# A change to a kernel

A Trainium2 kernel in raw Bass. Each change is traced through the code before it is run; then its result is given, and at the end why.

## The inputs

From the reference program:

~~~python
kernel_name = 'mk_adaln_d2_jaxref_r8_31ac50'
~~~

The reference program's inputs, by name, type and shape:

~~~text
L0_attn_q: float32 [8, 256, 128]
L0_attn_W_query: float32 [16, 128, 8]
L0_attn_W_key: float32 [16, 128, 8]
L0_attn_W_val: float32 [16, 128, 8]
L0_attn_W_out: float32 [16, 8, 128]
L0_ffn_gate_w: float32 [32, 128]
L0_ffn_expert_gate: float32 [32, 64, 128]
L0_ffn_expert_up: float32 [32, 64, 128]
L0_ffn_expert_down: float32 [32, 128, 64]
L0_ffn_shared_gate_w: float32 [64, 128]
L0_ffn_shared_up_w: float32 [64, 128]
L0_ffn_shared_down_w: float32 [128, 64]
L0_c: float32 [8, 128]
L0_wmod: float32 [128, 768]
L1_attn_Wqkv: float32 [128, 384]
L1_attn_bqkv: float32 [384]
L1_attn_Wln: float32 [128, 128]
L1_attn_bln: float32 [128]
L1_ffn_gamma_x: float32 [128]
L1_ffn_gamma_slot: float32 [128]
L1_ffn_slot_embeds: float32 [8, 64, 128]
L1_ffn_w1: float32 [128, 512]
L1_ffn_w2: float32 [512, 128]
L1_c: float32 [8, 128]
L1_wmod: float32 [128, 768]
~~~

## The kernel

This version passes the check below. Parts that the changes do not touch are left out, as marked.

~~~python
import itertools
from contextlib import ExitStack
import numpy as np
import concourse.bass as bass
from concourse import mybir
F32 = mybir.dt.float32
F32R = mybir.dt.float32r
ALU = mybir.AluOpType
ACT = mybir.ActivationFunctionType
AX = mybir.AxisListType
P = 128
B, S, D = 8, 256, 128
TB = S // P
TILES = B * TB
H, DK = 16, 8
HB = 4
HG = H // HB
STACK = HB * DK
M_ROW = 3 * STACK
DEEP = 3
MAXES = 2 * 2 * HB
QUAD = P // HB
E, I = 32, 64
EP = E // 2
NP = EP + 1
TOPK, GROUPS, TOPG = 8, 8, 4
# ... lines 27 to 32 stand in the diff
HC = HID // P
LN_EPS = 1e-5
ATTN_SCALE = float(1.0 / np.sqrt(DK))
L0A, L0F, L1A, L1F = range(4)
def row_constants():
    rows = np.zeros((P, HB, HG), np.float32)
    for g, i in itertools.product(range(HG), range(HB)):
# ... lines 40 to 42 left out
def norm_vector_stats(nc, dve, s, name, x_tiles, N, n):
    for t, x in enumerate(x_tiles):
        nc.vector.bn_stats(N["stats"][:, t, :], x).then_inc(s[name + "_stats"], 1)
    nc.vector.drain()
    for t in range(len(x_tiles)):
        nc.vector.bn_aggr(N["mv"][:, t, :], N["stats"][:, t, :]).then_inc(s[name + "_mv"], 1)
def norm_pool_rstd(nc, pool, s, name, k, T, N, n):
    pool.wait_ge(s[name + "_mv"], k * n)
    nc.gpsimd.tensor_tensor(N["veps"][:, 0:k], N["mv"][:, 0:k, 1], T["eps"][:, 0:k], ALU.add).then_inc(s[name + "_veps"], 1)
    pool.wait_ge(s[name + "_veps"], n)
    nc.gpsimd.tensor_tensor(N["rstd"][:, 0:k], N["veps"][:, 0:k], T["neg_half"][:, 0:k], ALU.pow).then_inc(s[name + "_rstd"], 1)
def norm_vector_apply(nc, dve, s, name, x_tiles, N, n):
    dve.wait_ge(s[name + "_rstd"], n)
    for t, x in enumerate(x_tiles):
        nc.vector.tensor_scalar(N["h0"][:, t, :], x, N["mv"][:, t, 0:1], N["rstd"][:, t:t + 1],
                                ALU.subtract, ALU.mult).then_inc(s[name + "_h0"], 1)
NORM_SEMS = ["stats", "mv", "veps", "rstd", "h0"]
def network(nc, A, out):
    with ExitStack() as ctx:
        def sb(name, shape, dt=F32):
            return ctx.enter_context(nc.sbuf_tensor(name, shape, dt))
        def sems(prefix, names, own=ctx):
            made = {n: nc.alloc_semaphore(f"{prefix}_{n}") for n in names}
            own.callback(nc.all_engine_barrier)
            own.callback(nc.clear_and_free_semaphores, list(made.values()))
            return made
        T = {}
        T["x"] = sb("x", [P, TILES, D])
        T["ident"] = sb("ident", [P, P])
        T["ones"] = sb("ones", [P, P])
        T["ones_r"] = sb("ones_r", [P, P], F32R)
        T["mod"] = sb("mod", [P, 4, 3, B])
        T["neg_half"] = sb("neg_half", [P, 8])
        T["half"] = sb("half", [P, 8])
# ... lines 77 to 85 left out
        T["gate_t"] = sb("gate_t", [P, E])
# ... lines 87 to 105 left out
        T["gb"] = sb("gb", [P, B, D])
        loads = sems("load", ["w2", "wo", "weights", "rows", "gates0", "gates1", "gates2"] + [f"part{i}" for i in range(6)])
# ... lines 108 to 120 stand in the diff
        T["gxr"] = sb("gxr", [P, D])
        mod_rows = nc.dram_tensor("mod_rows", (2 * B, D), F32, kind="Internal").ap()
        with ExitStack() as own:
            shapes = {"a": [P, 2, 512], "b": [P, 2, 512], "c": [P, 2, 512], "y": [P, 512], "o": [P, 512]}
            banks = {n: own.enter_context(nc.psum_tensor("t_" + n, shape, F32)) for n, shape in shapes.items()}
            T["wka"] = sb("wka", [P, B, 2 * D])
            T["sg"] = sb("sg", [P, 2, N2])
# ... lines 128 to 131 left out
            linear = linear_attention(nc, T, gate_rows, banks, own, sems)
            slot = slots(nc, T, out, loads, banks, own, sems)
            linear.slots, slot.linear = slot, linear
            experts(nc, T, A, loads, mod_rows, banks, own, sems, linear, slot)
class Stage:
    pass
def need(eng, sem, n):
    if not isinstance(n, int) or n > 0:
# ... lines 140 to 145 stand in the diff
            return own.enter_context(nc.sbuf_tensor("a_" + name, shape, dt))
        N, h0 = T["norm"], T["norm"]["h0"]
        ht = tmp("ht", [P, 2, S])
        ht_hi = tmp("ht_hi", [P, S], F32R)
        ht_lo = tmp("ht_lo", [P, S], F32R)
        qk_hi = tmp("qk_hi", [P, 2, S], F32R)
        qk_lo = tmp("qk_lo", [P, 2, S], F32R)
        qs, kblk, vaug, nm = T["qs"], T["kblk"], T["vaug"], T["nm"]
# ... lines 154 to 170 left out
        slot = tmp("slot", [P, SC, D])
        w1 = tmp("w1", [P, HID])
# ... lines 173 to 178 stand in the diff
        sn = tmp("sn", [P, SC])
        snm = tmp("snm", [P, SC])
        sr = tmp("sr", [P, SC])
        ring = [own.enter_context(nc.psum_tensor(f"a_ring{i}", [P, 2, S], F32)) for i in range(2)]
        st = [own.enter_context(nc.psum_tensor(f"a_st{i}", [P, 2, S], F32)) for i in range(2)]
        u = own.enter_context(nc.psum_tensor("a_u", [P, 2, S], F32))
        qk = own.enter_context(nc.psum_tensor("a_qk", [P, 2, S], F32))
        ma = own.enter_context(nc.psum_tensor("a_ma", [P, 512], F32))
        mb = own.enter_context(nc.psum_tensor("a_mb", [P, 512], F32))
        LATER = ["hi", "lo", "sq", "ss", "sn", "snm", "sr", "slot_n", "slot_ps", "se_t", "w1_hi", "w1_lo", "se_hi", "se_lo",
                 "mean0", "mean", "centred", "wo_b", "bvc", "mod_rows", "wv_ps", "wvt", "wvl_ps", "wvl"]
        FIRST = ["c", "x0", "x1", "x", "wmod_a", "wmod", "wqk", "wv", "rows", "const", "ident0", "vinit", "zero0", "qs0", "cs", "whi", "wlo",
                 "mod_a_ps", "mod_a", "mod_ps", "mod", "gate", "sgn", "size", "mag", "gates", "g_ps", "g_rows", "ones"]
        s = sems("a", ["w_" + n for n in LATER] + ["p_" + n for n in FIRST] + [c + "_" + n for c in "bnf" for n in NORM_SEMS] +
                 ["ht_ps", "ht", "ht_hi", "ht_lo", "v_ps", "v", "qk_ps", "qk_hi", "qk_lo", "stack", "stack2", "max",
# ... lines 194 to 199 stand in the diff
        STACKED, STACKED2 = 9 * 16, 6 * 16
        LAG = HALF + 3
# ... lines 202 to 234 left out
        with nc.Block() as block:
            @block.gpsimd
            def _(pool):
                def low(b, par):
                    pool.wait_ge(s["ht_hi"], b + 1)
                    nc.gpsimd.tensor_tensor(ht_lo[:, :], ht[:, par, :], ht_hi[:, :].bitcast(F32), ALU.subtract).then_inc(s["ht_lo"], 1)
                def window(b, par, inner=False):
                    front, back, tail, nxt, nxt2 = parts(b, inner)
                    if 2 <= b < 8:
                        for r in range(2):
                            w, hi, lo = expert_weights(b - 2, r)
                            pool.wait_ge(later["hi"], 2 * (b - 2) + r + 1)
                            nc.gpsimd.tensor_tensor(lo, w, hi.bitcast(F32), ALU.subtract).then_inc(later["lo"], 1)
# ... lines 248 to 253 stand in the diff
                        nc.gpsimd.tensor_tensor(T["wo_b"][:, :, :], T["wo_b"][:, :, :], T["wo"][:, :].unsqueeze(1).to_broadcast([P, B, D]),
                                                ALU.mult).then_inc(later["wo_b"], 1)
                    if b == 6:
                        pool.wait_ge(later["w1_hi"], 1)
                        nc.gpsimd.tensor_tensor(T["w1_lo"][:, :], w1[:, :], T["w1_hi"][:, :].bitcast(F32), ALU.subtract
# ... lines 259 to 261 left out
                nc.gpsimd.memset(T["half"][:, :], 0.5).then_inc(first["const"], 1)
                nc.gpsimd.memset(T["ident"][:, :], 0.0).then_inc(first["ident0"], 1)
# ... lines 264 to 272 left out
                nc.gpsimd.memset(nm[:, :, :], 0.0).then_inc(s["zero"], 1)
# ... lines 274 to 281 left out
                low(1, 1)
                nc.gpsimd.memset(kblk[2][0:M_ROW, :, :, :].bitcast(F32), 0.0).then_inc(s["zero"], 1)
# ... lines 284 to 290 stand in the diff
                    rows = gate_rows[B * site:B * (site + 1), :].rearrange("(a b) d -> a b d", a=1)
                    sp.dma_start(dst[:, :, :], rows.to_broadcast([P, B, D])).then_inc(loads[f"gates{i}"], 16)
                def expert_load(i):
# ... lines 294 to 298 left out
                    sp.dma_start(raw[i % 2][:, 0:(rows.stop - rows.start) * P].rearrange("p (e n) -> p e n", n=P), src).then_inc(loads[f"part{i}"], 16)
# ... lines 300 to 345 left out
            def _(dve):
# ... lines 347 to 358 left out
                def output(b, t):
# ... lines 360 to 363 left out
                    nc.vector.tensor_tensor(o[:, t, :, :], ut[:, :, 0:DK], rec[:, t, :].unsqueeze(2).to_broadcast([P, H, DK]),
                                            ALU.mult).then_inc(s["o"], 1)
                def negate(b, half):
                    dve.wait_ge(s["max"], 16 * b + HALF * (half + 1))
                    need(dve, s["mt_ps"], 2 * b + half)
                    g = slice(2 * half, 2 * half + 2)
                    m = mx[:, :, g, :].rearrange("p t g i -> p t (g i)")
                    hi, lo = (nm[:, :, M_ROW + l:M_ROW + MAXES:2] for l in range(2))
                    nc.vector.tensor_scalar(hi.bitcast(F32R), m, -1.0, None, ALU.mult).then_inc(s["nm_hi"], 1)
                    dve.wait_ge(s["nm_hi"], 2 * b + half + 1)
                    nc.vector.scalar_tensor_tensor(lo.bitcast(F32R), m, -1.0, hi, ALU.mult, ALU.subtract).then_inc(s["nm"], 1)
                def residual(b):
# ... lines 376 to 381 stand in the diff
                        nc.vector.tensor_tensor(slot_sq[:, :, :], slot[:, :, :], slot[:, :, :], ALU.mult).then_inc(later["sq"], 1)
                        dve.wait_ge(later["sq"], 1)
                        nc.vector.tensor_reduce(ss[:, :], slot_sq[:, :, :], AX.X, ALU.add).then_inc(later["ss"], 1)
                    if n == 2:
                        for w, m in ((T["wqkv"], wmean), (bqkv, bmean)):
                            nc.vector.tensor_reduce(m[:, 0, :], w[:, 0:2 * D].rearrange("p (j d) -> p j d", j=2), AX.X, ALU.add).then_inc(later["mean0"], 1)
                        dve.wait_ge(later["mean0"], 2)
                        for m in (wmean, bmean):
                            nc.vector.tensor_scalar(m[:, 1, :], m[:, 0, :], 1.0 / D, None, ALU.mult).then_inc(later["mean"], 1)
# ... lines 391 to 398 left out
                    if n == 4:
# ... lines 400 to 404 left out
                        nc.vector.tensor_tensor(slot[:, :, :], slot[:, :, :], sr[:, :].unsqueeze(2).to_broadcast([P, SC, D]),
                                                ALU.mult).then_inc(later["slot_n"], 1)
                    if n == 8:
                        dve.wait_ge(later["slot_ps"], 1)
                        nc.vector.tensor_scalar(se_t[:, :], ring[1][:, :, :].rearrange("p a n -> p (a n)"), T["gs"][:, 0:1], None,
                                                ALU.mult).then_inc(later["se_t"], 1)
# ... lines 411 to 413 left out
                        nc.vector.tensor_tensor(T["se_lo"][:, :], se_t[:, :], T["se_hi"][:, :].bitcast(F32), ALU.subtract).then_inc(later["se_lo"], 1)
                def window(b, par, inner=False):
                    front, back, tail, nxt, nxt2 = parts(b, inner)
# ... lines 417 to 430 stand in the diff
                        if front and k in (7, 15):
                            negate(b, k // HALF)
# ... lines 433 to 444 left out
                        if nxt2 and k == 8:
                            norm_vector_stats(nc, dve, s, "n", tiles(b + 2), N, b + 2)
# ... lines 447 to 452 stand in the diff
                            late(16 * (b - B) + k)
                nc.vector.memset(kblk[0][0:M_ROW, 2:4, :, :].bitcast(F32), 0.0).then_inc(first["zero0"], 1)
                nc.vector.memset(qs[0][M_ROW:P, :, :].bitcast(F32), 0.0).then_inc(first["qs0"], 1)
                dve.wait_ge(first["x0"], 16)
                norm_vector_stats(nc, dve, s, "b", tiles(0), N, 1)
                dve.wait_ge(first["whi"], 1)
# ... lines 459 to 467 stand in the diff
                norm_vector_stats(nc, dve, s, "n", tiles(1), N, 1)
                low(0)
                dve.wait_ge(s["ht_ps"], 1)
                norm_vector_apply(nc, dve, s, "n", tiles(1), N, 1)
                dve.wait_ge(first["mod_ps"], 1)
                mod_ps = ring[0][:, 0, 0:12 * B].rearrange("p (a k b) -> p a k b", a=4, k=3)
                nc.vector.tensor_copy(gate[:, :, :], mod_ps[:, :, 2, :]).then_inc(first["gate"], 1)
                nc.vector.tensor_scalar(sgn[:, :, :], mod_ps[:, :, 2, :], 0.0, 2.0, ALU.is_ge, ALU.mult).then_inc(first["sgn"], 1)
                dve.wait_ge(first["gate"], 1)
                nc.vector.scalar_tensor_tensor(size[:, :, :], gate[:, :, :], -1.0, gate[:, :, :], ALU.mult, ALU.max).then_inc(first["size"], 1)
                nc.vector.tensor_copy(T["mod"][:, L0F:, 0, :], mod_ps[:, L0F:, 0, :]).then_inc(first["mod"], 1)
                dve.wait_ge(first["size"], 1)
                nc.vector.tensor_scalar(mag[:, :, :], size[:, :, :], 0.25, None, ALU.max).then_inc(first["mag"], 1)
                nc.vector.tensor_scalar(T["mod"][:, L0F:, 1, :], mod_ps[:, L0F:, 1, :], 1.0, None, ALU.add).then_inc(first["mod"], 1)
# ... lines 482 to 488 left out
            def _(act):
                def modulated(b, par):
# ... lines 491 to 495 left out
                    nc.scalar.activation(ht[:, par, :], ma[:, 0:S], ACT.Identity, scale=T["mod"][:, L0A, 1, at(b)],
                                         bias=T["mod"][:, L0A, 0, at(b)]).then_inc(s["ht"], 1)
# ... lines 498 to 508 left out
                def exponentials(b, k):
# ... lines 510 to 513 left out
                    nc.scalar.activation(pt[:, g % 2, nt, 2 * ip:2 * ip + 2, :], st[k % 2][:, :, :], ACT.Exp,
                                         scale=ATTN_SCALE).then_inc(s["pt"], 1)
# ... lines 516 to 520 left out
                def high_weights(i, r):
                    w, hi, lo = expert_weights(i, r)
# ... lines 523 to 528 left out
                def window(b, par, inner=False):
                    front, back, tail, nxt, nxt2 = parts(b, inner)
                    for k in range(16):
# ... lines 532 to 537 left out
                        if tail and k == 8:
                            act.wait_ge(s["ot_ps"], b - 1)
                            need(act, s["xo"], b - 2)
                            nc.scalar.activation(ots[:, :], mb[:, 0:S], ACT.Copy).then_inc(s["ots"], 1)
# ... lines 542 to 546 left out
                            modulated(b + 2, par)
                        if back and k < LAG:
# ... lines 549 to 554 stand in the diff
                            nc.scalar.activation(T["bq"][:, :], ring[0][:, 0, D:D + 1], ACT.Copy).then_inc(later["wvt"], 1)
                            act.wait_ge(loads["rows"], 16)
                            nc.scalar.activation(T["g_rows"][0:2 * B, :], ring[0][0:2 * B, 1, D:2 * D], ACT.Copy).then_inc(later["mod_rows"], 1)
                        if b == B and k == 14:
                            act.wait_ge(later["wvl_ps"], 1)
                            nc.scalar.activation(T["wvl"][:, :], ring[0][:, 1, 0:D], ACT.Copy).then_inc(later["wvl"], 1)
                            nc.scalar.activation(T["rows8"][:, :, :], qk[0:B, :, :].rearrange("p a n -> p (a n)")[:, 0:3 * D]
                                                 .rearrange("p (j d) -> p j d", j=3), ACT.Copy).then_inc(later["wvl"], 1)
# ... lines 563 to 584 left out
            def _(pe):
# ... lines 586 to 592 left out
                        last = nc.tensor.transpose(ma[:, t * P:(t + 1) * P], h0[:, t, :], T["ident"][:, :])
# ... lines 594 to 614 left out
                def scores(b, k, par):
                    g, qt, ip = STEPS[k]
                    if k == 0:
                        pe.wait_ge(s["stack"], STACKED * (b + 1))
                        if b == 0:
                            pe.wait_ge(first["g_rows"], 1)
                            pe.wait_ge(first["mod"], 2)
# ... lines 622 to 625 left out
                    nc.tensor.matmul(ring[k % 2][:, :, :], qs[b % DEEP][0:M_ROW, g, qt * P:(qt + 1) * P],
                                     kblk[b % DEEP][0:M_ROW, 2 * ip:2 * ip + 2, g, :],
                                     start=True, stop=True).then_inc(s["s_ps"], 1)
                def maxima(b, half, nxt2):
                    pe.wait_ge(s["nm"], 2 * b + half + 1)
                    if half == 0:
                        pe.wait_ge(s["v"], b + 1)
                    elif nxt2:
# ... lines 634 to 639 stand in the diff
                def shifted(b, k, par):
                    g, nt, ip = STEPS[k]
                    if k % HALF == 0:
                        pe.wait_ge(s["mt"], 2 * b + k // HALF + 1)
                    if b < DEEP and k == 0:
                        pe.wait_ge(s["rows"], b + 1)
                        pe.wait_ge(first["qs0"], DEEP)
# ... lines 647 to 650 left out
                    last.then_inc(s["st_ps"], 1)
                def products(b, g, par):
                    pe.wait_ge(s["pt"], 16 * b + HB * (g + 1))
                    half = g // 2
# ... lines 655 to 669 left out
                        last = nc.tensor.transpose(mb[:, half * P:(half + 1) * P], us[:, half, t * P:(t + 1) * P], T["ident"][:, :])
# ... lines 671 to 674 left out
                        last = nc.tensor.transpose(mb[:, t * P:(t + 1) * P], o[:, t, :, :].rearrange("p h k -> p (h k)"), T["ident"][:, :])
# ... lines 676 to 687 left out
                            last = nc.tensor.transpose(ring[1][:, k // 2, (k % 2) * P:(k % 2 + 1) * P], slot[:, k, :], T["ident"][:, :])
# ... lines 689 to 693 left out
                        nc.tensor.transpose(ring[0][0:2 * B, 1, D:2 * D], T["mod"][:, L1F, 0:2, :].rearrange("p a b -> p (a b)"),
                                            T["ident"][:, :])
# ... lines 696 to 704 left out
                def window(b, par, inner=False):
                    front, back, tail, nxt, nxt2 = parts(b, inner)
                    for k in range(16):
# ... lines 708 to 727 left out
                        if isinstance(b, int) and b == 1 and k == 15:
                            pe.wait_ge(later["wo_b"], 1)
                        if tail and k == 10:
# ... lines 731 to 736 stand in the diff
                            late(16 * (b - B) + k)
                def modulation(k, dst):
# ... lines 739 to 748 left out
                for k in range(2, 12):
                    last = modulation(k, ring[0][:, 0, k * B:(k + 1) * B])
# ... lines 751 to 753 left out
                nc.tensor.transpose(st[0][0:4 * B, 0, 0:D], T["gates"][:, :, :].rearrange("p a b -> p (a b)"), T["ident"][:, :]).then_inc(first["g_ps"], 1)
                windows(window)
# ... lines 756 to 777 stand in the diff
    tmax = tmp("tmax", [P, NT])
    inv = tmp("inv", [P, NT])
    cw = tmp("cw", [P, NT, E])
    c2 = tmp("c2", [P, NT, 2, E])
    ct2 = tmp("ct2", [P, 2, N2], F32R)
# ... lines 783 to 789 left out
    s = sems("e", [c + "_" + n for c in "nf" for n in NORM_SEMS] +
# ... lines 791 to 805 left out
    with nc.Block() as block:
# ... lines 807 to 842 left out
        def _(dve):
            def tokens(n):
                return [T["x"][:, NT * n + t, :] for t in range(NT)]
            def route(n, p):
# ... lines 847 to 883 stand in the diff
                    dve.wait_ge(s["rest"], NT * (n + 1))
                    nc.vector.scalar_tensor_tensor(w[:, :, :].rearrange("p t e -> p (t e)"), rest[:, :, :].rearrange("p t e -> p (t e)"), 0.0,
                                                   masked[:, :, :].rearrange("p t e -> p (t e)"), ALU.is_lt, ALU.mult).then_inc(s["w"], 1)
                if p == 13:
                    dve.wait_ge(s["w"], n + 1)
                    nc.vector.tensor_reduce(total[:, :], w[:, :, :], AX.X, ALU.add).then_inc(s["total"], 1)
# ... lines 890 to 894 left out
                    nc.vector.tensor_tensor(cw[:, :, :], w[:, :, :], inv[:, :].unsqueeze(2).to_broadcast([P, NT, E]),
                                            ALU.mult).then_inc(s["cw"], 1)
# ... lines 897 to 906 left out
            def weigh(n):
# ... lines 908 to 910 left out
                if p < EP:
                    dve.wait_ge(s["wb"], EP * q + p + 1)
                    nc.vector.tensor_tensor(aw[:, n % AW, :], su[:, n % SU, :], w_ps[p % 2][:, :], ALU.mult).then_inc(s["aw"], 1)
                else:
                    nc.vector.tensor_copy(aw[:, n % AW, :], su[:, n % SU, :]).then_inc(s["aw"], 1)
            def residual(q):
                dve.wait_ge(s["o"], q + 1)
                xq = T["x"][:, NT * q:NT * (q + 1), :].rearrange("p a d -> p (a d)")
# ... lines 919 to 935 stand in the diff
                if q + 1 < STEPS:
                    route(q + 1, spot(q, p))
# ... lines 938 to 944 stand in the diff
                if n == PAIRS:
# ... lines 946 to 954 left out
        @block.scalar
# ... lines 956 to 971 stand in the diff
                    act.wait_ge(s["ct_ps"], n + 1)
                    nc.scalar.activation(ct2[0:2 * E, n % 2, :], o_ps[0:2 * E, :], ACT.Copy).then_inc(s["ct"], 1)
# ... lines 974 to 977 left out
            def high(n):
                act.wait_ge(s["aw"], n + 1)
                need(act, s["down"], n - HL + 1)
                nc.scalar.activation(aw_hi[:, n % HL, :], aw[:, n % AW, :], ACT.Copy).then_inc(s["aw_hi"], 1)
            def gate(q):
                act.wait_ge(s["down"], NP * (q + 1))
                need(act, s["o"], q)
# ... lines 985 to 996 stand in the diff
                q, p = divmod(n, NP)
                if q + 1 < STEPS:
                    route(q + 1, spot(q, p))
# ... lines 1000 to 1012 left out
        def _(pe):
            def route(n, p):
                if p == 5:
                    need(pe, s["n_h0"], NT * n)
                    need(pe, s["o_free"], n - 1)
                    for t in range(NT):
# ... lines 1019 to 1041 stand in the diff
                    nc.tensor.matmul(d, T["gu_hi"][:, j, p, :], x_hi, start=True, stop=False)
                    nc.tensor.matmul(d, T["gu_hi"][:, j, p, :], x_lo, start=False, stop=False)
                    nc.tensor.matmul(d, T["gu_lo"][:, j, p, :], x_hi, start=False, stop=True).then_inc(s[done], 1)
            def weights(n):
# ... lines 1046 to 1051 left out
            def down(n):
# ... lines 1053 to 1056 left out
                y, hi, lo = y_ps[:, :], aw_hi[:, n % HL, :], aw_lo[:, n % HL, :]
                nc.tensor.matmul(y, T["down_hi"][:, p, :], hi, start=(p == 0), stop=False)
                nc.tensor.matmul(y, T["down_lo"][:, p, :], hi, start=False, stop=False)
                nc.tensor.matmul(y, T["down_hi"][:, p, :], lo, start=False, stop=(p == EP)).then_inc(s["down"], 1)
            def output(q):
                pe.wait_ge(s["yts"], SB * (q + 1))
                need(pe, s["ct"], min(q + 2, STEPS))
# ... lines 1064 to 1078 stand in the diff
                for m in down_at(n):
                    down(m)
                if q + 1 < STEPS:
                    route(q + 1, spot(q, p))
# ... lines 1083 to 1093 left out
def linear_attention(nc, T, gate_rows, banks, own, sems):
    def tmp(name, shape, dt=F32):
        return own.enter_context(nc.sbuf_tensor("l_" + name, shape, dt))
    L = Stage()
    NT = TB * SB
    STEPS = B // SB
    LOW = 32
    N, h0 = T["norm"], T["norm"]["h0"]
# ... lines 1102 to 1104 left out
    bias = tmp("bias", [P, 3, D], F32R)
    pick0 = tmp("pick0", [P, B, P])
    pick = tmp("pick", [P, B, P], F32R)
    ht = tmp("ht", [P, N2])
# ... lines 1109 to 1139 left out
    def tokens(q):
# ... lines 1141 to 1143 left out
    def ht_ps(q):
# ... lines 1145 to 1161 left out
        nc.gpsimd.tensor_tensor(knr[:, :], kn[:, :], T["half"][:, 0:SB], ALU.pow).then_inc(s["knr"], 1)
    def pool_queries(pool, q):
        pool.wait_ge(s["n2"], q + 1)
        nc.gpsimd.tensor_tensor(nq[:, :], n2[:, :], T["half"][:, 0:NT], ALU.pow).then_inc(s["nq"], 1)
# ... lines 1166 to 1186 left out
        nc.vector.tensor_copy(bias[0:B, :, :], rows8[:, :, :]).then_inc(s["bias"], 1)
        dve.wait_ge(s["bias"], 1)
        nc.vector.tensor_tensor(bias[LOW:LOW + B, :, :], rows8[:, :, :], bias[0:B, :, :].bitcast(F32), ALU.subtract).then_inc(s["bias"], 1)
# ... lines 1190 to 1293 left out
    def scalar_front(act, q):
        act.wait_ge(s["ht_ps"], q + 1)
        need(act, s["ka"], q)
        for k in range(SB):
            b = SB * q + k
            nc.scalar.activation(ht[:, k * S:(k + 1) * S], ht_ps(q)[:, k * S:(k + 1) * S], ACT.Identity,
                                 scale=T["mod"][:, L1A, 1, b:b + 1], bias=T["mod"][:, L1A, 0, b:b + 1]).then_inc(s["ht"], 1)
# ... lines 1301 to 1312 left out
    def scalar_apply(act, q):
        act.wait_ge(s["nmr"], q - 1)
        act.wait_ge(s["ht_ps"], q)
        for t, x in enumerate(tokens(q)):
            nc.scalar.activation(h0[:, t, :], x, ACT.Identity, scale=N["rstd"][:, t:t + 1],
                                 bias=nmr[:, t:t + 1]).then_inc(s["n_h0"], 1)
# ... lines 1319 to 1341 left out
            last = nc.tensor.transpose(ht_ps(q)[:, t * P:(t + 1) * P], h0[:, t, :], T["ident"][:, :])
# ... lines 1343 to 1420 left out
def slots(nc, T, out, loads, banks, own, sems):
    def tmp(name, shape, dt=F32):
        return own.enter_context(nc.sbuf_tensor("s_" + name, shape, dt))
    Z = Stage()
    N, h0 = T["norm"], T["norm"]["h0"]
    ht = tmp("ht", [P, TB, D])
# ... lines 1427 to 1447 left out
    pa, pc, mb, ma = banks["a"], banks["c"], banks["y"], banks["o"]
# ... lines 1449 to 1474 left out
        nc.gpsimd.tensor_tensor(norm[:, :], ssum[:, :], T["half"][:, 0:TB], ALU.pow).then_inc(s["norm"], 1)
# ... lines 1476 to 1515 left out
        nc.vector.tensor_scalar(norm_m[:, :], norm[:, :], 1e-12, float(D) ** -0.5, ALU.max, ALU.mult).then_inc(s["nm"], 1)
# ... lines 1517 to 1534 left out
            nc.vector.tensor_scalar(d_tok[:, t, :], T["ident"][:, :], m_tok[:, t:t + 1], -1.0,
                                    ALU.mult, ALU.mult).then_inc(s["d"], 1)
        dve.wait_ge(s["m_slot"], b + 1)
        for k in range(SC):
            nc.vector.tensor_scalar(d_slot[:, k, :], T["ident"][:, :], m_slot[:, k:k + 1], -1.0,
                                    ALU.mult, ALU.mult).then_inc(s["d"], 1)
# ... lines 1541 to 1621 left out
            last = nc.tensor.transpose(ma[:, S + t * P:S + (t + 1) * P], xns[par][:, t, 0:D], T["ident"][:, :])
# ... lines 1623 to 1631 left out
        last = exact(pa[:, t, :], (xnt_hi[:, cols], xnt_lo[:, cols]), (T["se_hi"][:, :], T["se_lo"][:, :]), True)
# ... lines 1633 to 1691 left out
                    last = nc.tensor.transpose(mb[:, k * P:(k + 1) * P], sl[:, k, :], T["ident"][:, :])
# ... lines 1693 to 1764 left out
~~~

## The check

Each version is built for the chip and then run in the instruction-level simulator with its race detector on. The run must end, and the outputs must be finite and agree with the reference within bounds. A version can fail by a data race, a semaphore race, a deadlock, NaN or inf, wrong values, a read of memory that it has not written, or a refusal by the build. The simulator fills memory that was never written with NaN and refuses most reads of bytes that still belong to an earlier tile. The race detector takes semaphore waits and drains, with what follows from them, as order. Queue order serves between TensorE's matmuls and transposes, except in the row-tile case below; on another engine it does not order a compute instruction's write after an earlier compute instruction's read, whatever the distance. It also counts as data races, when nothing orders them, two engines on one PSUM bank and 32-partition quadrant, reads included; two matmuls from different row tiles of one tiling mode into one bank and quadrant; and two Pool instructions in which different Q7 cores both read or both write the same 16 partitions, the cores being counted from each operand's start partition. A wait on an engine's compute instruction covers its earlier compute instructions. Most reads of SBUF or PSUM bytes last written under another tensor's name are refused, padding included.

## Change 1, to the kernel above

~~~diff
--- before.py
+++ after.py
@@ -27,6 +27,7 @@
 EPG = E // GROUPS
 SB = 2
 N2 = SB * S
+NT = TB * SB
 SLOTS = 512
 SC = SLOTS // P
 HID = 512
@@ -108,13 +109,14 @@
         gate_rows = nc.dram_tensor("gate_rows", (4 * B, D), F32, kind="Internal").ap()
         T["norm"] = {"stats": sb("stats", [P, TB * SB, 6]), "mv": sb("mv", [P, TB * SB, 2]), "veps": sb("veps", [P, 8]),
                      "rstd": sb("rstd", [P, 8]), "h0": sb("h0", [P, TB * SB, D])}
+        T["qs0"] = sb("qs0", [P, HG, S], F32R)
+        T["nm"] = sb("nm", [P, TB, P])
         with ExitStack() as held:
             def hold(name, shape, dt=F32):
                 return held.enter_context(nc.sbuf_tensor("a_" + name, shape, dt))
-            T["qs"] = [hold(f"qs{i}", [P, HG, S], F32R) for i in range(DEEP)]
+            T["qs"] = [T["qs0"]] + [hold(f"qs{i}", [P, HG, S], F32R) for i in range(1, DEEP)]
             T["kblk"] = [hold(f"kblk{i}", [P, HB, HG, S], F32R) for i in range(DEEP)]
             T["vaug"] = [hold(f"vaug{i}", [P, TB * H * QUAD + QUAD // 2]) for i in range(2)]
-            T["nm"] = hold("nm", [P, TB, P])
             attention(nc, T, A, loads, gate_rows, sems)
         T["w2"] = sb("w2", [P, HC, D])
         T["shr"], T["scr"] = T["wo_b"], T["wln_b"]
@@ -140,6 +142,10 @@
         eng.wait_ge(sem, n)
 def at(i, n=1):
     return slice(i, i + n) if isinstance(i, int) else bass.ds(i, n)
+def routed(T):
+    masked = T["nm"][:, 0, :].rearrange("p (t e) -> p t e", e=E)
+    top = T["nm"][:, 1, 0:NT * TOPK].rearrange("p (t k) -> p t k", k=TOPK)
+    return masked, top
 def attention(nc, T, A, loads, gate_rows, sems):
     with ExitStack() as own:
         def tmp(name, shape, dt=F32):
@@ -173,6 +179,14 @@
         wvt = tmp("wvt", [P, D])
         bvc = tmp("bvc", [P, B])
         raw = [wmod[:, :, :].rearrange("p l n -> p (l n)"), tmp("raw", [P, (EP // 2 + 1) * P])]
+        h2 = T["qs0"][:, :, :].rearrange("p g s -> p (g s)")
+        h2_hi, h2_lo, rt = h2[:, 0:N2], h2[:, N2:2 * N2], raw[0][:, N2:2 * N2]
+        score = raw[0][:, 0:NT * E].rearrange("p (t e) -> p t e", t=NT)
+        gsum = raw[0][:, 128:176].rearrange("p (t g) -> p t g", t=NT)
+        best = raw[0][:, 176:208].rearrange("p (t g) -> p t g", t=NT)
+        left = raw[0][:, 208:256].rearrange("p (t g) -> p t g", t=NT)
+        gmask = raw[0][:, 256:288].rearrange("p (t g) -> p t g", t=NT)
+        masked, top = routed(T)
         slot_sq = raw[1][:, 0:SC * D].rearrange("p (c d) -> p c d", d=D)
         se_t = slot_sq[:, :, :].rearrange("p c d -> p (c d)")
         ss = tmp("ss", [P, SC])
@@ -194,6 +208,7 @@
                   "s_ps", "nm_hi", "nm", "mt_ps", "mt", "st_ps", "pt", "pv", "us", "ut_ps", "rec", "o",
                   "ot_ps", "ots", "xo", "x1", "blocks", "zero", "rows"], own)
         later = {n: s["w_" + n] for n in LATER}
+        early = sems("r", ["tps", "ht", "hi", "lo", "lg", "score", "fill", "gsum", "best", "seek", "left", "gmask", "masked", "top"], own)
         first = {n: s["p_" + n] for n in FIRST}
         STEPS = [(g, t, ip) for g in range(HG) for ip in range(2) for t in range(TB)]
         HALF = len(STEPS) // 2
@@ -248,6 +263,8 @@
                     if nxt2:
                         norm_pool_rstd(nc, pool, s, "n", TB, T, N, b + 2)
                         low(b + 2, par)
+                    if b == B - 1:
+                        norm_pool_rstd(nc, pool, s, "f", NT, T, N, 1)
                     if b == 0:
                         pool.wait_ge(loads["wo"], 16)
                         pool.wait_ge(loads["gates0"], 16)
@@ -284,7 +301,6 @@
                 windows(window)
                 pool.wait_ge(later["ss"], 1)
                 nc.gpsimd.tensor_tensor(sn[:, :], ss[:, :], T["half"][:, 0:SC], ALU.pow).then_inc(later["sn"], 1)
-                norm_pool_rstd(nc, pool, s, "f", TB * SB, T, N, 1)
             @block.sync
             def _(sp):
                 def gates_onto(i, site, dst):
@@ -376,6 +392,33 @@
                     dve.wait_ge(s["xo"], b + 1)
                     xb = T["x"][:, at(TB * b, TB), :].rearrange("p a d -> p (a d)")
                     nc.vector.tensor_tensor(xb, xb, mb[:, 0:S], ALU.add).then_inc(s["x1"], 1)
+                def best_groups():
+                    nc.vector.memset(gsum[:, :, GROUPS:], -5.0).then_inc(early["fill"], 1)
+                    dve.wait_ge(early["score"], 1)
+                    nc.vector.tensor_reduce(gsum[:, :, 0:GROUPS], score.rearrange("p t (g k) -> p t g k", k=EPG),
+                                            AX.X, ALU.add).then_inc(early["gsum"], 1)
+                    dve.wait_ge(early["gsum"], 1)
+                    for t in range(NT):
+                        nc.vector.max(best[:, t, :], gsum[:, t, 0:GROUPS]).then_inc(early["best"], 1)
+                    dve.wait_ge(early["best"], NT)
+                    nc.vector.memset(best[:, :, TOPG:], -5.0).then_inc(early["seek"], 1)
+                    dve.wait_ge(early["seek"], 1)
+                    dve.wait_ge(early["fill"], 1)
+                def best_experts():
+                    for t in range(NT):
+                        nc.vector.match_replace(left[:, t, :], best[:, t, :], gsum[:, t, :], -1.0).then_inc(early["left"], 1)
+                    dve.wait_ge(early["left"], NT)
+                    nc.vector.tensor_scalar(gmask, left[:, :, 0:GROUPS], 0.0, None, ALU.is_lt).then_inc(early["gmask"], 1)
+                    dve.wait_ge(early["gmask"], 1)
+                    dve.wait_ge(s["mt_ps"], 2 * B)
+                    nc.vector.tensor_tensor(masked.rearrange("p t (g k) -> p (t g) k", k=EPG),
+                                            score.rearrange("p t (g k) -> p (t g) k", k=EPG),
+                                            gmask.rearrange("p t g -> p (t g)").unsqueeze(2).to_broadcast([P, NT * GROUPS, EPG]),
+                                            ALU.mult).then_inc(early["masked"], 1)
+                    dve.wait_ge(early["masked"], 1)
+                    for t in range(NT):
+                        nc.vector.max(top[:, t, :], masked[:, t, :]).then_inc(early["top"], 1)
+                    dve.wait_ge(early["top"], NT)
                 def late(n):
                     if n == 0:
                         dve.wait_ge(later["lo"], 12)
@@ -417,14 +460,6 @@
                     if isinstance(b, int) and b == B:
                         dve.wait_ge(loads["weights"], 10 * 16)
                     for k, (g, qt, ip) in enumerate(STEPS):
-                        if isinstance(b, int) and b == B and k in (3, 6):
-                            tokens = [T["x"][:, t, :] for t in range(TB * SB)]
-                            if k == 3:
-                                dve.wait_ge(s["x1"], SB)
-                                norm_vector_stats(nc, dve, s, "f", tokens, N, 1)
-                            else:
-                                dve.wait_ge(s["ht_ps"], B)
-                                norm_vector_apply(nc, dve, s, "f", tokens, N, 1)
                         if front:
                             dve.wait_ge(s["s_ps"], 16 * b + k + 1)
                             nc.vector.tensor_reduce(mx[:, qt, g, 2 * ip:2 * ip + 2], ring[k % 2][:, :, :], AX.X, ALU.max).then_inc(s["max"], 1)
@@ -447,6 +482,19 @@
                         if nxt2 and k == 11:
                             dve.wait_ge(s["ht_ps"], b + 2)
                             norm_vector_apply(nc, dve, s, "n", tiles(b + 2), N, b + 2)
+                        if b == B - 1 and k == 8:
+                            dve.wait_ge(s["x1"], SB)
+                            norm_vector_stats(nc, dve, s, "f", [T["x"][:, t, :] for t in range(NT)], N, 1)
+                        if b == B - 1 and k == 11:
+                            dve.wait_ge(s["ht_ps"], B)
+                            norm_vector_apply(nc, dve, s, "f", [T["x"][:, t, :] for t in range(NT)], N, 1)
+                        if b == B and k == 1:
+                            dve.wait_ge(early["hi"], 1)
+                            nc.vector.tensor_tensor(h2_lo, rt, h2_hi.bitcast(F32), ALU.subtract).then_inc(early["lo"], 1)
+                        if b == B and k == 13:
+                            best_groups()
+                        if b == B + 1 and k == 6:
+                            best_experts()
                         if tail and k == 12:
                             residual(b - 2)
                         if isinstance(b, int) and b >= B:
@@ -459,9 +507,9 @@
                 nc.vector.tensor_tensor(T["wqk_lo"][:, :, :], wqk[:, :, :], T["wqk_hi"][:, :, :].bitcast(F32), ALU.subtract).then_inc(first["wlo"], 1)
                 norm_vector_apply(nc, dve, s, "b", tiles(0), N, 1)
                 dve.wait_ge(first["mod_a_ps"], 1)
-                early = ring[1][:, 0, 0:2 * B].rearrange("p (k b) -> p k b", k=2)
-                nc.vector.tensor_copy(T["mod"][:, L0A, 0, :], early[:, 0, :]).then_inc(first["mod_a"], 1)
-                nc.vector.tensor_scalar(T["mod"][:, L0A, 1, :], early[:, 1, :], 1.0, None, ALU.add).then_inc(first["mod_a"], 1)
+                mod_a = ring[1][:, 0, 0:2 * B].rearrange("p (k b) -> p k b", k=2)
+                nc.vector.tensor_copy(T["mod"][:, L0A, 0, :], mod_a[:, 0, :]).then_inc(first["mod_a"], 1)
+                nc.vector.tensor_scalar(T["mod"][:, L0A, 1, :], mod_a[:, 1, :], 1.0, None, ALU.add).then_inc(first["mod_a"], 1)
                 for i in range(1, DEEP):
                     nc.vector.memset(qs[i][M_ROW:P, :, :].bitcast(F32), 0.0).then_inc(first["qs0"], 1)
                 dve.wait_ge(first["x1"], 16)
@@ -549,6 +597,19 @@
                             exponentials(b - 1, k + 16 - LAG)
                         if front and k >= LAG:
                             exponentials(b, k - LAG)
+                        if b == B - 1 and k == 14:
+                            act.wait_ge(early["tps"], 1)
+                            act.wait_ge(first["mod"], 2)
+                            act.wait_ge(later["lo"], 10)
+                            act.wait_ge(s["st_ps"], 16 * (B - 1))
+                            for i in range(SB):
+                                nc.scalar.activation(rt[:, i * S:(i + 1) * S], ma[:, i * S:(i + 1) * S], ACT.Identity, scale=T["mod"][:, L0F, 1, i:i + 1],
+                                                     bias=T["mod"][:, L0F, 0, i:i + 1]).then_inc(early["ht"], 1)
+                            act.wait_ge(early["ht"], SB)
+                            nc.scalar.activation(h2_hi, rt, ACT.Copy).then_inc(early["hi"], 1)
+                        if b == B and k == 11:
+                            act.wait_ge(early["lg"], 1)
+                            nc.scalar.activation(score.rearrange("p t e -> p (t e)"), ma[:, S:S + NT * E], ACT.Sigmoid).then_inc(early["score"], 1)
                         if b == B and k == 12:
                             act.wait_ge(later["wv_ps"], 1)
                             nc.scalar.activation(wvt[:, :], ring[0][:, 0, 0:D], ACT.Copy).then_inc(later["wvt"], 1)
@@ -634,6 +695,8 @@
                         pe.wait_ge(s["ht"], b + 3)
                     else:
                         pe.wait_ge(s["mt"], 2 * b + 1)
+                    if half == 1 and b == B - 1:
+                        pe.wait_ge(early["ht"], SB)
                     for t in range(TB):
                         last = nc.tensor.transpose(ma[:, t * P:(t + 1) * P], nm[:, t, :], T["ident"][:, :])
                     last.then_inc(s["mt_ps"], 1)
@@ -731,6 +794,20 @@
                             project_out(b - 2)
                         if nxt2 and k == 13:
                             transposed(b + 2)
+                        if b == B - 1 and k == 13:
+                            pe.wait_ge(s["f_h0"], NT)
+                            pe.wait_ge(s["v"], B)
+                            pe.wait_ge(s["mt"], 2 * B - 1)
+                            for t in range(NT):
+                                last = nc.tensor.transpose(ma[:, t * P:(t + 1) * P], h0[:, t, :], T["ident"][:, :])
+                            last.then_inc(early["tps"], 1)
+                        if b == B and k == 2:
+                            pe.wait_ge(loads["weights"], 10 * 16)
+                            pe.wait_ge(early["ht"], SB)
+                            for t in range(NT):
+                                last = nc.tensor.matmul(ma[:, S + t * E:S + (t + 1) * E], rt[:, t * P:(t + 1) * P], T["gate_t"][:, :],
+                                                        start=True, stop=True)
+                            last.then_inc(early["lg"], 1)
                         if back and k == 15:
                             heads(b - 1, 0)
                         if isinstance(b, int) and b >= B:
@@ -756,22 +833,21 @@
 def experts(nc, T, A, loads, mod_rows, banks, own, sems, linear, slot):
     def tmp(name, shape, dt=F32):
         return own.enter_context(nc.sbuf_tensor("e_" + name, shape, dt))
-    NT = TB * SB
     STEPS = B // SB
     PAIRS = NP * STEPS
     AHEAD = 4
     SU, AW, HL = AHEAD + 1, 3, 4
     N, h0 = T["norm"], T["norm"]["h0"]
-    h2_hi = tmp("h2_hi", [P, 2, N2], F32R)
-    h2_lo = tmp("h2_lo", [P, 2, N2], F32R)
+    h2_0, h2_1 = T["qs0"][:, :, :].rearrange("p g s -> p (g s)"), tmp("h2_1", [P, 2 * N2], F32R)
+    h2_hi = [h[:, 0:N2] for h in (h2_0, h2_1)]
+    h2_lo = [h[:, N2:2 * N2] for h in (h2_0, h2_1)]
     ht = tmp("ht", [P, N2])
     score = tmp("score", [P, NT, E])
     gsum = tmp("gsum", [P, NT, GROUPS + TOPG])
     best = tmp("best", [P, NT, GROUPS])
     left = tmp("left", [P, NT, GROUPS + TOPG])
     gmask = tmp("gmask", [P, NT, GROUPS])
-    masked = tmp("masked", [P, NT, E])
-    top = tmp("top", [P, NT, TOPK])
+    masked, top = routed(T)
     rest = tmp("rest", [P, NT, E])
     w = tmp("w", [P, NT, E])
     total = tmp("total", [P, NT])
@@ -847,37 +923,37 @@
                 if p == 1 and n > 0:
                     norm_vector_stats(nc, dve, s, "n", tokens(n), N, n)
                 if p == 3 and n > 0:
-                    dve.wait_ge(s["ht_ps"], n)
+                    need(dve, s["ht_ps"], n - 1)
                     norm_vector_apply(nc, dve, s, "n", tokens(n), N, n)
                 if p == 7:
-                    dve.wait_ge(s["hi"], n + 1)
-                    nc.vector.tensor_tensor(h2_lo[:, n % 2, :], ht[:, :], h2_hi[:, n % 2, :].bitcast(F32),
+                    dve.wait_ge(s["hi"], n)
+                    nc.vector.tensor_tensor(h2_lo[n % 2], ht[:, :], h2_hi[n % 2].bitcast(F32),
                                             ALU.subtract).then_inc(s["lo"], 1)
                 if p == 9:
-                    dve.wait_ge(s["score"], n + 1)
+                    dve.wait_ge(s["score"], n)
                     nc.vector.tensor_reduce(gsum[:, :, 0:GROUPS], score[:, :, :].rearrange("p t (g k) -> p t g k", k=EPG),
                                             AX.X, ALU.add).then_inc(s["gsum"], 1)
-                    dve.wait_ge(s["gsum"], n + 1)
+                    dve.wait_ge(s["gsum"], n)
                     for t in range(NT):
                         nc.vector.max(best[:, t, :], gsum[:, t, 0:GROUPS]).then_inc(s["best"], 1)
-                    dve.wait_ge(s["best"], NT * (n + 1))
+                    dve.wait_ge(s["best"], NT * n)
                     nc.vector.memset(best[:, :, TOPG:], -5.0).then_inc(s["seek"], 1)
-                    dve.wait_ge(s["seek"], n + 1)
+                    dve.wait_ge(s["seek"], n)
                 if p == 10:
                     for t in range(NT):
                         nc.vector.match_replace(left[:, t, :], best[:, t, :], gsum[:, t, :], -1.0).then_inc(s["left"], 1)
-                    dve.wait_ge(s["left"], NT * (n + 1))
+                    dve.wait_ge(s["left"], NT * n)
                     nc.vector.tensor_scalar(gmask[:, :, :], left[:, :, 0:GROUPS], 0.0, None, ALU.is_lt).then_inc(s["gmask"], 1)
-                    dve.wait_ge(s["gmask"], n + 1)
+                    dve.wait_ge(s["gmask"], n)
                     nc.vector.tensor_tensor(masked[:, :, :].rearrange("p t (g k) -> p (t g) k", k=EPG),
                                             score[:, :, :].rearrange("p t (g k) -> p (t g) k", k=EPG),
                                             gmask[:, :, :].rearrange("p t g -> p (t g)").unsqueeze(2).to_broadcast([P, NT * GROUPS, EPG]),
                                             ALU.mult).then_inc(s["masked"], 1)
-                    dve.wait_ge(s["masked"], n + 1)
+                    dve.wait_ge(s["masked"], n)
                 if p == 11:
                     for t in range(NT):
                         nc.vector.max(top[:, t, :], masked[:, t, :]).then_inc(s["top"], 1)
-                    dve.wait_ge(s["top"], NT * (n + 1))
+                    dve.wait_ge(s["top"], NT * n)
                 if p == 12:
                     for t in range(NT):
                         nc.vector.match_replace(rest[:, t, :], top[:, t, :], masked[:, t, :], -1.0).then_inc(s["rest"], 1)
@@ -919,17 +995,14 @@
                 nc.vector.tensor_tensor(xq, xq, o_ps[:, :], ALU.add).then_inc(s["o_free"], 1)
             nc.vector.memset(gsum[:, :, GROUPS:], -5.0).then_inc(s["fill"], 1)
             dve.wait_ge(s["fill"], 1)
+            route(0, 12)
+            route(0, 13)
             spots = T["ident"][:, 0:2 * E].rearrange("r (l e) -> r l e", l=2).unsqueeze(3).to_broadcast([P, 2, E, I])
             nc.vector.tensor_tensor(sel[:, :, :].rearrange("r p (e i) -> r (p e) i", e=2), spots[:, 0, :, :], spots[:, 1, :, :],
                                     ALU.add).then_inc(s["sel"], 1)
-            for p in range(12):
-                route(0, p)
             for n in range(PAIRS + TAIL):
                 if n < PAIRS:
                     gated(n)
-                if n < AHEAD:
-                    for p in ((12,), (13,), (), ())[n]:
-                        route(0, p)
                 for m in weigh_at(n):
                     weigh(m)
                 q, p = divmod(n, NP)
@@ -938,7 +1011,7 @@
                 if p == 10 and q == STEPS - 1:
                     norm_vector_stats(nc, dve, s, "f", tokens(0), N, 1)
                 if p == 13 and q == STEPS - 1:
-                    dve.wait_ge(s["ht_ps"], STEPS)
+                    dve.wait_ge(s["ht_ps"], STEPS - 1)
                     norm_vector_apply(nc, dve, s, "f", tokens(0), N, 1)
                 if n == 20:
                     linear.vector_weights(dve)
@@ -956,16 +1029,16 @@
         def _(act):
             def route(n, p):
                 if p == 6:
-                    act.wait_ge(s["ht_ps"], n + 1)
-                    need(act, s["lg"], n)
+                    act.wait_ge(s["ht_ps"], n)
+                    need(act, s["lg"], n - 1)
                     for k in range(SB):
                         b = SB * n + k
                         nc.scalar.activation(ht[:, k * S:(k + 1) * S], o_ps[:, k * S:(k + 1) * S], ACT.Identity,
                                              scale=T["mod"][:, L0F, 1, b:b + 1], bias=T["mod"][:, L0F, 0, b:b + 1]).then_inc(s["ht"], 1)
-                    act.wait_ge(s["ht"], SB * (n + 1))
-                    nc.scalar.activation(h2_hi[:, n % 2, :], ht[:, :], ACT.Copy).then_inc(s["hi"], 1)
+                    act.wait_ge(s["ht"], SB * n)
+                    nc.scalar.activation(h2_hi[n % 2], ht[:, :], ACT.Copy).then_inc(s["hi"], 1)
                 if p == 8:
-                    act.wait_ge(s["lg"], n + 1)
+                    act.wait_ge(s["lg"], n)
                     nc.scalar.activation(score[:, :, :].rearrange("p a e -> p (a e)"), o_ps[:, 0:NT * E],
                                          ACT.Sigmoid).then_inc(s["score"], 1)
                 if p == 16:
@@ -985,12 +1058,10 @@
                 for k in range(SB):
                     nc.scalar.activation(yts[:, k * S:(k + 1) * S], y_ps[:, k * S:(k + 1) * S], ACT.Copy,
                                          scale=T["gates"][:, L0F, SB * q + k:SB * q + k + 1]).then_inc(s["yts"], 1)
-            for p in range(9):
-                route(0, p)
             for n in range(PAIRS + TAIL):
                 if n < PAIRS:
                     silu(n)
-                if n == AHEAD - 1:
+                if n == AHEAD - 2:
                     route(0, 16)
                 for m in weigh_at(n - 1):
                     high(m)
@@ -1019,23 +1090,23 @@
                         last = nc.tensor.transpose(o_ps[:, t * P:(t + 1) * P], h0[:, t, :], T["ident"][:, :])
                     last.then_inc(s["ht_ps"], 1)
                 if p == 7:
-                    pe.wait_ge(s["ht"], SB * (n + 1))
+                    pe.wait_ge(s["ht"], SB * n)
                     for t in range(NT):
                         last = nc.tensor.matmul(o_ps[:, t * E:(t + 1) * E], ht[:, t * P:(t + 1) * P], T["gate_t"][:, :],
                                                 start=True, stop=True)
                     last.then_inc(s["lg"], 1)
                 if p == 16:
                     pe.wait_ge(s["c_lo"], n + 1)
-                    pe.wait_ge(s["score"], n + 1)
+                    need(pe, s["score"], n)
                     for t in range(NT):
                         last = nc.tensor.transpose(o_ps[0:2 * E, t * P:(t + 1) * P], c2[:, t, :, :].rearrange("p l e -> p (l e)"),
                                                    T["ident"][:, :])
                     last.then_inc(s["ct_ps"], 1)
             def project(n):
                 q, p = divmod(n, NP)
-                x_hi, x_lo = h2_hi[:, q % 2, :], h2_lo[:, q % 2, :]
+                x_hi, x_lo = h2_hi[q % 2], h2_lo[q % 2]
                 if p == 0:
-                    pe.wait_ge(s["lo"], q + 1)
+                    need(pe, s["lo"], q)
                 for j, (dst, done, free) in enumerate(((g_ps, "g", "silu"), (u_ps, "u", "su"))):
                     need(pe, s[free], n - 1)
                     d = dst[n % 2][:, :]
@@ -1064,15 +1135,13 @@
                 for t in range(NT):
                     last = nc.tensor.transpose(o_ps[:, t * P:(t + 1) * P], yts[:, t * P:(t + 1) * P], T["ident"][:, :])
                 last.then_inc(s["o"], 1)
-            for p in range(8):
-                route(0, p)
             pe.wait_ge(s["sel"], 1)
             pe.wait_ge(s["below"], 1)
             for n in range(PAIRS + TAIL):
                 q, p = divmod(n, NP)
                 if n < PAIRS:
                     project(n)
-                if n == AHEAD - 1:
+                if n == AHEAD - 2:
                     route(0, 16)
                 for m in weigh_at(n):
                     weights(m)
~~~

### Trace

1. Hunks in order.
- `NT` becomes a module constant.
- `qs0` and `nm` move to the outer scope; `routed(T)` views `nm` as `masked` and `top`.
- Attention gains views: `h2_hi`/`h2_lo` over `qs0`; `score`, `gsum`, `best`, `left`, `gmask` and `rt` over `raw[0]`. It also gains 14 `early` semaphores.
- Pool's "f" norm moves from after the windows to window 7.
- DVE gets `best_groups` and `best_experts`. Its "f" stats/apply move from window 8 (k 3, 6) to window 7 (k 8, 11), lo comes at window 8 k 1, and a local is renamed `mod_a`.
- ACT gets the modulated read of `ma` (window 7 k 14) and the sigmoid (window 8 k 11).
- PE gets the wait in `maxima`, transposes at window 7 k 13 and logits at window 8 k 2.
- `experts` uses `h2_0` = `qs0`, drops n = 0 up to p 11, lowers its counts by one, and runs route(0,16) at n = 2.

2. Shapes. `qs0` is [P, 4, 256], so 1024 columns: hi 0:512, lo 512:1024. `masked` is 128 columns (4×32), `top` is 32 (4×8). In `raw[0]`: score 0:128, gsum 128:176 (4×12), best 176:208, left 208:256, gmask 256:288, rt 512:1024. These are disjoint. Expert loads reach up to 8×128 = 1024 columns of it, so 1024 fits.

3. Space. The outer scope takes 4096+1024 bytes that attention held before. Experts drop 8192+640 and add 4096, so that phase grows by 384 bytes. The full total cannot be formed from the printed lines.

4. Names. Experts read n = 0 `masked`, `top`, hi and lo. Are they written under the same tensors? Yes: `nm` and `qs0` are the same outer tensors in both stages. The barrier callback of `sems(..., own)` orders the stages. Local `early` would have shadowed the dictionary on DVE; the rename to `mod_a` removes that.

5. "f" stats at window 7 k 8. `wait_ge(s["x1"], SB)` gives batches 0 and 1, which are tiles 0..3. `mv` was last read by the apply for batch 7 in window 5. DVE has since waited `s_ps` for batch 7, whose scores follow from that h0 through the transposes, ht, qk and the stack. `h0` is rewritten after `ht_ps` reaches 8, so PE has read it. The RAW on rstd follows from `f_rstd` inside apply.

6. Pool position. In window 7 Pool first needs `later["hi"]` 12, then `f_mv` 4, which DVE issues at k 8. DVE k 11 waits for `f_rstd`, PE k 13 for `f_h0`, ACT k 14 for tps. Would ACT issue `high_weights` for part 5 only after k 14? The ACT line is left out. In window 5 Pool also passes hi 8 before the norm that DVE k 11 applies and PE k 13 transposes. The chain has the same shape, so no cycle is shown.

7. PE k 13 waits `mt` 15. Can that hang? ACT's `exponentials(7, 0)` at k 11 needs `st_ps` 113, and `shifted(7, 0)` needs `mt` 15. PE must therefore have issued `maxima(7, 0)` already if its shifted keeps pace with ACT. `v` 8 and `mt` 15 free both halves of `ma`. The transposes fill 4×128 = 512 columns, one bank.

8. ACT k 14 writes `rt` and hi. `lo` 10 covers part 4 on `raw[0]` (2×4+2), and Pool's waits on hi cover ACT's own reads. `st_ps` 112 covers batches 0..6, so batch 6, the last on `qs0`, has been consumed. `mod` 2 and the `early["ht"]` wait cover the RAWs. PE's next transposes into `ma` 0:256, in `maxima(7, 1)`, wait `early["ht"]` 2. That closes the WAR and the bank against ACT's read.

9. Window 8 k 1: DVE waits `early["hi"]` 1, which implies both ht writes and the `qs0` release. The output is F32R and the inputs are F32 views in SBUF, which is legal.

10. Window 8 k 2: logits go to `ma[:, 256:384]` after `weights` and `early["ht"]`. Who else is on this bank? `maxima(7, 1)` writes `ma[:, 0:256]`, and its result is read to make `mt` 16. The Trainium skill's PSUM page says a collision is per bank and quadrant even at disjoint columns. The logits do not wait `mt` 16 themselves. If `maxima(7, 1)` is issued after them, the `mt` reader's wait on `mt_ps` covers both. If it comes before, safety needs `shifted(7, 8)`, which waits `mt` 16, to lie before the logits. ACT takes `exponentials(7, 8)` at window 8 k 3 (k+5), so PE's shifted sits near there. The placement is in left-out lines 708 to 727, so this stays an open risk and is not a finding.

11. Sigmoid at k 11 waits `lg`. Could `maxima` still be writing the bank? By k 3 ACT has waited `st_ps` of batch 7 step 8, which follows `mt` 16, so that write is done. The score write into `raw[0]` comes after the earlier `lo` 10 wait on the same ACT queue.

12. `best_groups` at k 13: the gsum memset follows DVE's `early["hi"]` wait, hence the part 4 release. Score, gsum, best and seek are each waited; `fill` is waited before match_replace. `best_experts` at window 9 k 6 exists, since `residual(7)` needs window 9. It waits left, gmask and `mt_ps` 16 before writing `nm`, which PE had read through transposes. `top` is waited to 4.

13. Experts counts. n = 1: `ht_ps` 1, `ht` 2, `hi` 1, `lg` 1, `score` 1, `best` 4, each awaited as n, SB·n or NT·n. n = 3: `ht_ps` 3, and the closing "f" apply waits STEPS−1 = 3. `project` at q = 0 needs nothing; q = 1 needs `lo` 1. `rest`, `w` and `c_lo` keep n+1 because n = 0 still runs p 12 and 13.

14. WARs in experts. At n = 2 ACT rewrites `h2_0` after `ht_ps` 2, which PE issues after every project of q = 0. `ht` is rewritten after `lg` 1, and DVE's read of it is covered because project(q = 1) waited `lo` 1. `masked` at n = 1 follows `w` 1 and `top` follows `rest` 4, both waited by DVE.

15. route(0,16) at n = 2: PE needs `c_lo` 1 from DVE's route(0,13) and helpers issued before the loop; ACT then needs `ct_ps` 1. The old DVE list also ended n = 0 at p 13. Pool's lines there are left out. `sel` now follows routing on DVE and only PE's wait for it is printed, so nothing cyclic is visible.

16. Semaphores: the printed attention names plus 14 and the loads stay well under 256, the count on the core, of which some are reserved.

17. Weighing: no printed line fails. The riskiest new access is the logits write into bank `ma` beside the `mt` reader; it is closed only if `shifted(7, 8)` with `pe.wait_ge(s["mt"], ...)` precedes it or the maxima follow it. A data race there is the main alternative, then a hang from an unseen issue position. The forecast is a pass.

Verdict before the run: it passes the check (chance of passing: 69 in 100).

### Result

The version failed with a data race.

~~~text
PsumBankConflict: PSUM bank conflict (core 0): Activation READ(a_ma) and the earlier PE WRITE(a_ma) both use PSUM bank 6, partitions 96-127, and nothing orders them: the earlier instruction is PE instruction #783 and engine Activation is only synchronized with PE instructions through #777.
Prior Instruction I-2824 :  PE Matmult out=[dt.float32@a_ma_set+352:[[512, 128], [1, 32]]] in=[dt.float32@gate_t_set:[[32, 128], [1, 32]], dt.float32@a_wmod_set+896:[[1536, 128], [1, 128]]] start_tensor_calc=True stop_tensor_calc=True tile_size=(128, 128) tile_position=(0, 0)  update:S[r_lg]++1
Current Instruction I-1550 : ACT Activation wait:S[a_mt_ps]>=16 out=[dt.float32r@a_qs1_set+98816:[[1024, 16], [1, 512]]] in=[dt.float32@a_ma_set+49152:[[512, 16], [0, 2], [1, 256]], 0, 1, 0] func=ActivationFunctionType.Copy  update:S[a_mt]++1
~~~

## Trying a fix

Step 10 named this risk. PE #783 is the logits matmul for t = 3 (column 256 + 96 = 352, `r_lg`); ACT's `a_mt` read follows `mt_ps` 16, reaching only PE #777. PE must wait for `mt` 2·B = 16 before the logits, since `early["ht"]` predates that read.

~~~diff
--- before.py
+++ after.py
@@ -805,4 +805,5 @@
                             pe.wait_ge(loads["weights"], 10 * 16)
                             pe.wait_ge(early["ht"], SB)
+                            pe.wait_ge(s["mt"], 2 * B)
                             for t in range(NT):
                                 last = nc.tensor.matmul(ma[:, S + t * E:S + (t + 1) * E], rt[:, t * P:(t + 1) * P], T["gate_t"][:, :],
~~~

The sixteenth `mt` increment completes ACT's last read of transposed maxima, so all four logits matmuls follow it in bank 6. ACT must issue that copy before `exponentials(7, 8)` at window 8 k 3, while `lg` is awaited only at k 11. A hang needs the copy to sit behind PE work issued after the logits; likely none exists. No count or space changes. A later fault hidden by this first stop is the larger risk. Chance of passing: 80 in 100.

The patched version passed the check.

The run confirms that the wait closes the reported race, that no hang follows from it and that this check finds no second fault; the patched version was not run on a chip. The places where ACT issues the last `mt` copy and PE issues `maxima(7, 1)` and `shifted(7, 8)` stand in left-out lines, so it is the run, not the printed code, that rules out a hang. The patch cures the fault. It gives up the overlap of the logits with the last `mt` copy. A later k up to ACT's `lg` wait at k 11, with the same wait, is another possible place.

## Why change 1 failed

The deciding rule comes from the Trainium skill's PSUM page: two engines on one bank and quadrant collide even at disjoint columns, with error 1004 and mostly wrong data for the reader. A chip could be harmed whenever the two overlap in time. Before the change, no printed PE write to `ma` followed `maxima(7, 1)` in the attention stage, so the copy's own wait on the transposes was order enough.

The trace in hindsight. Step 10 found the right pair and the right rule, and noted "The logits do not wait `mt` 16 themselves." It then called this "an open risk and is not a finding", since `shifted(7, 8)` might come first. No printed line put it first: PE's issue position for it is left out. `LAG = HALF + 3` is 11, so ACT reaches step 8 of batch 7 in `exponentials(b - 1, k + 16 - LAG)` only at window 8 k = 3, while the logits stood at k == 2. That gave more reason to ask for a wait of their own.

Step 11 does not help. It orders ACT's later sigmoid after `mt` 16, not PE's write after ACT's copy. Step 17 named the data race as the main alternative but still forecast a pass, although no printed line closed it. Its "no printed line fails" is false: the printed logits matmul is the line that fails. The message also settles the two cases of step 10: `mt_ps` 16 reaches only PE #777, before #783, so `maxima(7, 1)` came first and nothing held the logits until `mt` 16.

Step 16 gives no count behind "well under 256", but it holds: 99 printed attention names, 14 `early` ones and 13 loads make 126.

To carry over. When a new matmul writes unused columns of a PSUM bank, list every access by another engine, read or write, to that bank in the quadrants written, at any column. For each one, require an order: PE waits for its completion before the matmul, or the other engine waits for the matmul before its access. A reader's wait on an earlier PE write does not order it against a matmul issued after that write.
